# A change to a kernel

A Trainium2 kernel in raw Bass. Each change is traced through the code before it is run; then its result is given, and at the end why.

## The inputs

From the reference program:

~~~python
kernel_name = 'mk_xattn_ffn_d2_seqx_r4_84d180'
~~~

The reference program's inputs, by name, type and shape:

~~~text
x: float32 [2, 1024, 256]
ctx_1024: float32 [2, 154, 256]
mask_Bx1xSxS2_ik1: int32 [2, 1, 1024, 154]
L0_xattn_Wq: float32 [256, 256]
L0_xattn_Wk: float32 [256, 256]
L0_xattn_Wv: float32 [256, 256]
L0_ffn_w1: float32 [1024, 256]
L0_ffn_b1: float32 [1024]
L0_ffn_w2: float32 [256, 1024]
L0_ffn_b2: float32 [256]
L1_xattn_wq: float32 [256, 256]
L1_xattn_wk: float32 [256, 256]
L1_xattn_wv: float32 [256, 256]
L1_xattn_wo: float32 [256, 256]
L1_xattn_bq: float32 [256]
L1_xattn_bk: float32 [256]
L1_xattn_bv: float32 [256]
L1_xattn_bo: float32 [256]
L1_ffn_w1: float32 [1024, 256]
L1_ffn_b1: float32 [1024]
L1_ffn_w2: float32 [256, 1024]
L1_ffn_b2: float32 [256]
~~~

## The kernel

This version passes the check below. Parts that the changes do not touch are left out, as marked.

~~~python
from contextlib import ExitStack
import concourse.bass as bass
from concourse import mybir
ALU = mybir.AluOpType
ACT = mybir.ActivationFunctionType
AX_X = mybir.AxisListType.X
F32 = mybir.dt.float32
F32R = mybir.dt.float32r
BF16 = mybir.dt.bfloat16
F16 = mybir.dt.float16
F8 = mybir.dt.float8e4
I32 = mybir.dt.int32
U8 = mybir.dt.uint8
P = 128
B, S, D = 2, 1024, 256
NK = 154
KA = P
KR = NK - KA
H, HD = 16, 16
F = 1024
DC = D // P
FC = F // P
TB = 512
NBLK = B * S // TB
BPB = S // TB
TPB = TB // P
TPS = S // P
NT = B * S // P
HG = 4
# ... lines 30 to 35 stand in the diff
LN_EPS = 1e-5
Q_EPS = 1e-8
# ... lines 38 to 40 left out
def layers_kernel(nc, x, ctxT, maskT, ident, groupsel, wq0, wk0T, wv0T, w1_0, b1_0, w2_0, b2_0,
                  wq1T, wk1T, wv1T, wo1T, bq1, bk1, bv1, bo1, w1_1T, b1_1, w2_1T, b2_1, out):
    with ExitStack() as ctx:
        def sb(name, shape, dt=F32):
            return ctx.enter_context(nc.sbuf_tensor(name, shape, dt))
        def rounded_view(name, shape):
            with nc.sbuf_tensor(name, shape, F32R) as view:
                return view
        credits = {"pe": [], "act": [], "dve": [], "pool": [], "sp": []}
        credit_of = {}
        def sem(name):
            return ctx.enter_context(nc.semaphore(name))
        def ring(engine, name, n=1):
            s = sem(name)
# ... lines 55 to 57 left out
        def done(s, n):
            return n + credit_of.get(s.name, 0)
# ... lines 60 to 62 left out
        ps = ctx.enter_context(nc.psum_tensor("ps", [P, 8, 512], F32))
        x_sb = sb("x_sb", [P, NT, D])
        stage = sb("stage", [P, TPB, D])
# ... lines 66 to 71 stand in the diff
        shift_c = sb("shift_c", [P, 1])
        rn_c = sb("rn_c", [P, 1])
        ctx_sb = sb("ctx_sb", [P, DC, B * NK])
        big_r = rounded_view("big_r", [P, 8192])
        big = sb("big", [P, FC * B * S])
# ... lines 77 to 85 left out
        oT = big[:, 10240:12288].rearrange("p (g t) -> p g t", g=NG)
        attn = big[:, 12288:13312].rearrange("p (j d) -> p j d", j=TPB)
# ... lines 88 to 93 left out
        r2 = sb("r2", [P, 5024])
        wq0_sb = r2[:, 0:512].rearrange("p (c d) -> p c d", c=DC)
        wk0_sb = r2[:, 512:1024].rearrange("p (c d) -> p c d", c=DC)
        wv0_sb = r2[:, 1024:1536].rearrange("p (c d) -> p c d", c=DC)
        probs = r2[:, 0:616].rearrange("p (j n) -> p j n", j=TPB)
        k0T = r2[:, 1536:2152].rearrange("p (c n) -> p c n", c=DC)
        g0 = r2[:, 2152:2768].rearrange("p (c n) -> p c n", c=DC)
        v0a = r2[:, 2768:3280].rearrange("p (b d) -> p b d", b=B)
# ... lines 102 to 109 stand in the diff
        rinv = sb("rinv", [P, NT])
        r3 = sb("r3", [P, 4096])
        w1q = r3[:, 0:1024].bitcast(BF16).rearrange("p (m d) -> p m d", m=FC)
# ... lines 113 to 119 stand in the diff
        xnTh = rounded_view("xnTh", [P, DC, TB])
        xnT = sb("xnT", [P, DC, TB])
        xnTl = sb("xnTl", [P, DC, TB], F32R)
# ... lines 123 to 132 left out
        b2row = sb("b2row", [P, D])
        rowmax, xmax = sb("rowmax", [P, NT]), sb("xmax", [P, NT])
        sc = sb("sc", [P, 8])
        s1w, r1w, b1i = sb("s1w", [P, FC]), sb("r1w", [P, FC]), sb("b1i", [P, FC])
# ... lines 137 to 153 stand in the diff
        mask = sb("mask", [P, 2, B * S], U8)
        rden = sb("rden", [P, TPB, H])
        w1el = rounded_view("w1el", [P, DC, F])
# ... lines 157 to 160 left out
        d_k0, d_q0, d_f0, d_mask, d_l1, d_f1, stored = (
            sem(n) for n in ("d_k0", "d_q0", "d_f0", "d_mask", "d_l1", "d_f1", "stored"))
        d_x = [sem(f"d_x{blk}") for blk in range(NBLK)]
        passed = sem("passed")
        raw_zero, pool_const, dve_const = sem("raw_zero"), sem("pool_const"), sem("dve_const")
# ... lines 166 to 173 stand in the diff
                self.stats, self.mv = ring("dve", f"ln{n}_stats"), ring("dve", f"ln{n}_mv")
                self.nmean = ring("pool", f"ln{n}_nmean")
                self.var, self.rstd, self.nmr, self.xn = (sem(f"ln{n}_{s}") for s in ("var", "rstd", "nmr", "xn"))
# ... lines 177 to 180 left out
        a_nmax, a_rmax, a_rinv = sem("a_nmax"), sem("a_rmax"), sem("a_rinv")
# ... lines 182 to 184 left out
        s_chain, s_col, g_T, s_max, g_bc, s_in_ok, s_hid_ok, s_row_ok = (
            sem(n) for n in ("s_chain", "s_col", "g_T", "s_max", "g_bc", "s_in_ok", "s_hid_ok", "s_row_ok"))
        b_rn, b_rnd, b_T, b_xq, b_xqT = sem("b_rn"), sem("b_rnd"), sem("b_T"), sem("b_xq"), ring("act", "b_xqT", 2)
        b_mm, b_h = sem("b_mm"), ring("dve", "b_h", 2)
        c_rn, c_rnd, c_hqa, c_hqd, c_x2 = sem("c_rn"), sem("c_rnd"), sem("c_hqa"), sem("c_hqd"), ring("pool", "c_x2")
        c_mm, c_mul = ring("pe", "c_mm", 2 * TPB), ring("dve", "c_mul", TPB)
        q_mm, q_hi, q_lo, q_xb = ring("pe", "q_mm"), ring("act", "q_hi", 2), ring("dve", "q_lo", 2), sem("q_xb")
        t_qk, t_pv, t_OT, t_aT, t_op = (ring("pe", "t_" + n, c) for n, c in
                                        (("qk", UNITS), ("pv", NG), ("OT", TPB), ("aT", TPB), ("op", TPB)))
        t_exp, t_oT, t_aTe = ring("act", "t_exp", 2), ring("act", "t_oT", 2), sem("t_aTe")
        t_msk, t_rden = sem("t_msk"), sem("t_rden")
        t_attn, t_x3 = ring("dve", "t_attn", 1), ring("dve", "t_x3", 1)
        f_mm, f_h8 = ring("pe", "f_mm", 1), ring("act", "f_h8", 4)
        f_out = ring("pe", "f_out", 2 * TPB)
# ... lines 199 to 204 stand in the diff
            return first if isinstance(blk, int) and blk == 0 else 6
        def tiles(blk, j=0, n=1):
# ... lines 207 to 222 left out
        def norm_tile_stats(dve, ln, src, t, j):
            dve.wait_ge(ln.mv, done(ln.mv, t - j))
            held(dve)
            nc.vector.bn_stats(st[:, j, :], src[:, bass.ds(t, 1), :]).then_inc(ln.stats, 1)
# ... lines 227 to 258 left out
        def _(sp):
            chunks = "(c p) n -> p c n"
            def row(v):
                return v.rearrange("(a d) -> a d", a=1).partition_broadcast(P)
            def load_x(blk):
                sp.dma_start(x_sb[:, TPB * blk:TPB * (blk + 1), :],
                             x[TB * blk:TB * (blk + 1), :].rearrange("(t p) d -> p t d", p=P)).then_inc(d_x[blk], 16)
            sp.dma_start(ctx_sb[:], ctxT.rearrange(chunks, p=P)).then_inc(d_k0, 16)
            sp.dma_start(wk0_sb, wk0T.rearrange(chunks, p=P)).then_inc(d_k0, 16)
            load_x(0)
            sp.dma_start(wq0_sb, wq0.rearrange(chunks, p=P)).then_inc(d_q0, 16)
            sp.dma_start(wv0_sb, wv0T.rearrange(chunks, p=P)).then_inc(d_q0, 16)
            sp.dma_start(idf[:], ident).then_inc(d_q0, 16)
            sp.dma_start(gsel[:], groupsel).then_inc(d_q0, 16)
            for blk in range(1, NBLK):
                load_x(blk)
            sp.dma_start(w1raw, w1_0.rearrange("(m p) d -> p m d", p=P)).then_inc(d_f0, 16)
            sp.dma_start(w2raw, w2_0.rearrange("(c p) f -> p c f", p=P)).then_inc(d_f0, 16)
            sp.dma_start(b1c[:], b1_0).then_inc(d_f0, 16)
            sp.dma_start(b2row[:], row(b2_0)).then_inc(d_f0, 16)
            sp.dma_start(mraw[:, 0, :], maskT[0:KA, :]).then_inc(d_mask, 16)
            sp.wait_ge(raw_zero, 1)
            for j in range(HG):
                sp.dma_start(mraw[QD * j:QD * j + KR, 1, :], maskT[KA:NK, :]).then_inc(d_mask, 16)
            sp.dma_start(w2e, w2_1T.rearrange("(m p) d -> p m d", p=P)).then_inc(d_f1, 16)
# ... lines 284 to 290 stand in the diff
            sp.dma_start(b1e[:], b1_1).then_inc(d_f1, 16)
            sp.dma_start(b2erow[:], row(b2_1)).then_inc(d_f1, 16)
            out_v = out.rearrange("(t p) d -> p t d", p=P)
            with sp.Fori(0, NBLK) as blk:
                sp.wait_ge(f_y, done(f_y, TPB * blk + TPB))
                sp.dma_start(out_v[:, tiles(blk, 0, TPB), :], x3[:, tiles(blk, 0, TPB), :]).then_inc(stored, 16)
            sp.wait_ge(stored, 16 * NBLK)
        @block.tensor
        def _(pe):
            mm = nc.tensor.matmul
            give_credits(pe, "pe")
            def bank(k, n, m=P):
                return ps[0:m, k, 0:n]
# ... lines 304 to 309 left out
            pe.wait_ge(d_q0, 64)
# ... lines 311 to 333 left out
            def prob_turn(t, j):
# ... lines 335 to 337 left out
                nc.tensor.transpose(ps[0:KR, 4 + j % 2, P:2 * P], probs[:, j, KA:NK], idf[:]).then_inc(a_PT, 1)
            def values0(t, j):
                pe.wait_ge(a_probT, done(a_probT, t + 1))
                pe.wait_ge(a_x1, done(a_x1, t - 1))
                b = bass.ds(t // TPS, 1)
# ... lines 343 to 355 stand in the diff
                for k in range(DC):
                    mm(bank(6 + b, D), ctx_sb[:, k, b * NK:b * NK + KA], wv1_sb[:, k, :], start=(k == 0),
                       stop=(k == DC - 1))
                for k in range(DC):
                    last = mm(ps[:, 6 + b, D:2 * D], ctxr[:, b, k, :, :].rearrange("p h q -> p (h q)"), wv1_sb[:, k, :],
                              start=(k == 0), stop=(k == DC - 1))
                last.then_inc(v_mm, 1)
            def spread_max(n, at):
                pe.wait_ge(s_col, n)
                nc.tensor.transpose(ps[0:1, at, 0:P], sc[:, 0:1], idf[:]).then_inc(g_T, 1)
                pe.wait_ge(s_max, n)
                mm(ps[:, at, P:P + 1], ones_sb[0:1, :], sc[0:1, 1:2], start=True, stop=True).then_inc(g_bc, 1)
            pe.wait_ge(w_q, 2)
            pe.wait_ge(dve_const, 2)
            for c in range(DC):
                o = ps[:, 4 + c, :].bitcast(BF16)
# ... lines 372 to 378 stand in the diff
                last = mm(ps[:, 2, c * P:(c + 1) * P], ones_sb[:], diag2[:, c, :], start=True, stop=True)
# ... lines 380 to 424 left out
            def second(blk, ms=range(FC)):
# ... lines 426 to 438 left out
                for j in range(TPB):
                    mm(bank(4 + j, D), ones_sb[0:1, :], bqrow[0:1, :], start=False, stop=True,
                       skip_group_check=True).then_inc(c_mm, 1)
# ... lines 442 to 449 stand in the diff
                for n, (w, r, k) in enumerate(terms):
                    last = mm(bank(prep_bank(blk, 2) + g % 2, TB), w[:, k, g * P:(g + 1) * P], r[:, k, :],
                              start=(n == 0), stop=(n == len(terms) - 1))
                last.then_inc(q_mm, 1)
# ... lines 454 to 474 stand in the diff
                u0 = UNITS // 2 * half
                pe.wait_ge(t_msk, UNITS * blk + u0 + 3 + 2 * gg)
# ... lines 477 to 479 left out
                o = 4 + g % 2
# ... lines 481 to 503 stand in the diff
            def out_proj(j, blk):
                pe.wait_ge(t_aTe, TPB * blk + j + 1)
                for k in range(DC):
                    last = mm(ps[:, 7, D:2 * D], attnT[:, k, j * P:(j + 1) * P], wo1_sb[:, k, :],
                              start=(k == 0), stop=(k == DC - 1))
                last.then_inc(t_op, 1)
            def turn(j, blk):
                if blk == 0 and j == 0:
                    pe.wait_ge(b_h, done(b_h, FC * NBLK // 2))
                if j < 2 and blk > 1:
                    pe.wait_ge(t_attn, done(t_attn, TPB * (blk - 1)))
                    pe.wait_ge(t_x3, done(t_x3, TPB * (blk - 1)))
                norm_turn(pe, LN[2], TPB * blk + j, j, prep_bank(blk, 0))
            def attention(b, blk, first, last):
                for step, n in ((scores, 0), (out_turn, 0), (scores, 1), (attn_turn, 0), (out_turn, 1), (scores, 2),
                                (out_proj, 0), (scores, 3), (attn_turn, 1), (out_turn, 2), (scores, 4), (out_proj, 1),
# ... lines 520 to 526 stand in the diff
                        if not last:
# ... lines 528 to 541 stand in the diff
            def turn3(j, blk):
                norm_turn(pe, LN[3], TPB * blk + j, j)
# ... lines 544 to 561 left out
            pe.wait_ge(e_w2, 1)
            pe.wait_ge(e_lo, 1)
# ... lines 564 to 584 left out
        def _(act):
            give_credits(act, "act")
            act.wait_ge(p_k, 1)
            nc.scalar.copy(k0T, ps[:, 0:DC, 0:B * NK]).then_inc(p_ke, 1)
            act.wait_ge(p_v, 1)
            nc.scalar.copy(v0a, ps[:, 2:2 + B, 0:D]).then_inc(p_ve, 1)
            nc.scalar.copy(v0r[0:KR], ps[0:KR, 4:4 + B, 0:D]).then_inc(p_ve, 1)
            act.wait_ge(p_g, 1)
            nc.scalar.copy(g0, ps[:, 0:DC, 0:B * NK]).then_inc(p_ge, 1)
# ... lines 594 to 597 left out
            def copy0(t, j):
                act.wait_ge(LN[0].T, done(LN[0].T, t + 1))
                act.wait_ge(a_alpha, done(a_alpha, t + 1 - TPB))
                nc.scalar.copy(xnT[:, :, j * P:(j + 1) * P], turned(j)).then_inc(LN[0].xnT, 1)
            def prob(t, j):
                act.wait_ge(a_nmax, t + 1)
                act.wait_ge(a_PT, done(a_PT, t + 1 - TPB))
                nc.scalar.activation(probs[:, j, :], ps[:, 2 + j % 2, 0:NK], ACT.Exp, bias=nmax[:, bass.ds(t, 1)],
                                     accum_out=rsum[:, bass.ds(t, 1)]).then_inc(a_prob, 1)
            def prob_copy(t, j):
                act.wait_ge(a_PT, done(a_PT, t + 1))
                act.wait_ge(a_AV, done(a_AV, t + 1 - TPB))
                nc.scalar.copy(probT[:, j, 0, :], ps[:, 4 + j % 2, 0:P])
                nc.scalar.copy(probT[0:KR, j, 1, :], ps[0:KR, 4 + j % 2, P:2 * P]).then_inc(a_probT, 1)
            in_steps(act, ((apply0, 0), (copy0, 1), (prob, 3), (prob_copy, 4)))
# ... lines 613 to 619 stand in the diff
            act.wait_ge(LN[1].nmr, NBLK)
            for t in range(NT - TPB, NT):
                nc.scalar.activation(xn1[:, t, :], x_sb[:, t, :], ACT.Identity, bias=nmr[:, t:t + 1],
# ... lines 623 to 643 left out
            with act.Fori(0, NBLK) as blk:
                for m in range(MD, FC):
                    h = hid[:, m, bass.ds(TB * blk, TB)]
                    nc.scalar.activation(h, h, ACT.Copy, bias=RN, scale=sc2[:, m:m + 1]).then_inc(c_rn, 1)
                act.wait_ge(c_mm, done(c_mm, TPB * (blk - 1)))
                for m in range(PACT, FC):
                    act.wait_ge(c_rn, (FC - MD) * blk + m - MD + 1)
# ... lines 651 to 659 stand in the diff
                    act.wait_ge(LN[2].nmr, blk + 1)
# ... lines 661 to 667 stand in the diff
                act.wait_ge(t_pv, done(t_pv, NG * (blk - 1) + 2 * (u // (UNITS // 2)) + 2))
                nc.scalar.activation(exps[:, u], ps[:, 2 * (u % 2):2 * (u % 2) + 2, :], ACT.Exp, scale=HD ** -0.5,
                                     bias=shift_c[:]).then_inc(t_exp, 1)
            def group_copy(g, blk):
                act.wait_ge(t_pv, done(t_pv, NG * blk + g + 1))
                act.wait_ge(t_OT, done(t_OT, TPB * blk))
                nc.scalar.copy(oT[:, g, :], ps[:, 4 + g % 2, :]).then_inc(t_oT, 1)
            def out_copy(j, blk):
                act.wait_ge(t_aT, done(t_aT, TPB * blk + j + 1))
                act.wait_ge(t_op, done(t_op, TPB * (blk - 1) + j + 1))
                nc.scalar.copy(attnT[:, :, j * P:(j + 1) * P],
                               ps[:, 7, 0:D].rearrange("p (c t) -> p c t", c=DC)).then_inc(t_aTe, 1)
            def attention(blk, first, last):
                for step, n in ((exp, 0), (exp, 1), (out_copy, 0), (exp, 2), (exp, 3), (out_copy, 1), (apply, 0),
# ... lines 682 to 688 stand in the diff
                        if not last:
                            step(n, blk + 1)
                    elif not first:
                        step(n, blk - 1)
            act.wait_ge(LN[0].T, done(LN[0].T, NT))
            for j in range(TPB):
# ... lines 695 to 701 stand in the diff
                attention(blk, False, False)
            attention(NBLK - 1, False, True)
# ... lines 704 to 707 left out
            def xn3_hi(j, blk):
                act.wait_ge(LN[3].T, done(LN[3].T, TPB * blk + j + 1))
                nc.scalar.copy(xn3T[:, 0, :, bass.ds(P * (TPB * blk + j), P)], turned(j)).then_inc(LN[3].xnT, 1)
# ... lines 711 to 733 left out
        def _(pool):
# ... lines 735 to 756 left out
            for b in range(B):
                nc.gpsimd.tensor_copy(
                    ctxr[:, b, :, :, 0:KR],
                    ctx_sb[:, :, b * NK + KA:(b + 1) * NK].unsqueeze(2).broadcast_to((P, DC, HG, KR))).then_inc(k_ctxr, 1)
            for blk in range(2, NBLK):
                norm_rstd(pool, LN[0], blk)
            def apply1(blk):
                pool.wait_ge(LN[1].nmr, blk + 1)
                for t in range(TPB * blk, TPB * (blk + 1)):
                    nc.gpsimd.tensor_scalar(xn1[:, t, :], x_sb[:, t, :], rstd[:, t:t + 1], nmr[:, t:t + 1], ALU.mult,
                                            ALU.add).then_inc(LN[1].xn, 1)
            pool.wait_ge(w_sc, 1)
            for w, r, n in ((w1raw, rw1, FC), (w2raw, rw2, DC)):
                for m in range(n):
                    nc.gpsimd.tensor_scalar(w[:, m, :], w[:, m, :], r[:, m:m + 1], RN, ALU.mult, ALU.add).then_inc(w_rn, 1)
# ... lines 772 to 774 left out
            nc.gpsimd.tensor_scalar(w1q, w1raw, 1.0, -RN, ALU.mult, ALU.add).then_inc(w_q, 1)
            norm_rstd(pool, LN[1], 1)
            apply1(1)
            nc.gpsimd.tensor_scalar(w2q, w2raw, 1.0, -RN, ALU.mult, ALU.add).then_inc(w_q, 1)
            norm_rstd(pool, LN[1], 2)
# ... lines 780 to 798 stand in the diff
                nc.gpsimd.tensor_tensor(x_sb[:, tiles(blk, 0, TPB), :], x_sb[:, tiles(blk, 0, TPB), :], ymul[:],
                                        ALU.add).then_inc(c_x2, 1)
                norm_rstd(pool, LN[2], blk)
            def bias(blk):
                pool.wait_ge(LN[2].xn, TPB * blk + TPB)
                nc.gpsimd.tensor_tensor(x_sb[:, tiles(blk, 0, TPB), :], x_sb[:, tiles(blk, 0, TPB), :],
                                        bo1row[:].unsqueeze(1).broadcast_to((P, TPB, D)), ALU.add).then_inc(q_xb, 1)
            bias(0)
            bias(1)
            for g in range(NG):
                pool.wait_ge(t_qk, done(t_qk, UNITS * (BPB - 1) + last_unit(g) + 1))
# ... lines 810 to 814 left out
            nc.gpsimd.tensor_copy(w1eh[:], w1e_sb[:]).then_inc(e_hi, 1)
            pool.wait_ge(e_hi, 1)
            nc.gpsimd.tensor_tensor(w1el[:], w1e_sb[:], w1eh[:].bitcast(F32), ALU.subtract).then_inc(e_lo, 1)
# ... lines 818 to 821 left out
        def _(dve):
# ... lines 823 to 834 left out
            norm_stats0(0)
            norm_stats0(1)
            dve.wait_ge(d_q0, 64)
            nc.vector.tensor_copy(idb[:], idf[:]).then_inc(dve_const, 1)
            def neg_max(t, j):
                dve.wait_ge(a_alpha, done(a_alpha, t + 1))
                nc.vector.tensor_reduce(nmax[:, bass.ds(t, 1)], ps[:, 2 + j % 2, 0:NK], AX_X, ALU.max,
                                        negate=True).then_inc(a_nmax, 1)
            def add(t, j):
# ... lines 844 to 848 left out
                nc.vector.scalar_tensor_tensor(out=x_sb[:, tile, :], in0=ps[:, 6 + j % 2, 0:D], scalar=rinv[:, tile],
                                               in1=x_sb[:, tile, :], op0=ALU.mult, op1=ALU.add).then_inc(a_x1, 1)
# ... lines 851 to 857 left out
            def weights(n):
# ... lines 859 to 865 left out
                elif n == 4:
                    dve.wait_ge(w_abs, 4)
                    for sw in (sw1, sw2):
                        nc.vector.tensor_scalar(sw[:], sw[:], Q_EPS, 1.0 / 127.0, ALU.max, ALU.mult).then_inc(w_s, 1)
# ... lines 870 to 882 left out
            def spread_max(n, at, s):
                dve.wait_ge(g_T, n)
                nc.vector.tensor_reduce(sc[0:1, 1:2], ps[0:1, at, 0:P], AX_X, ALU.max).then_inc(s_max, 1)
# ... lines 886 to 892 stand in the diff
                                               op1=ALU.subtract).then_inc(k_lo, 1)
            def masks(k):
                nc.vector.tensor_scalar(mask[:, k, :], mraw[:, k, :], 0, None, ALU.not_equal).then_inc(m_ok, 1)
            dve.wait_ge(d_mask, 16 * (1 + HG))
# ... lines 897 to 903 left out
            for c in range(DC):
                nc.vector.tensor_scalar(diag2[:, c, :], idf[:], sw2[:, c:c + 1], None, ALU.mult).then_inc(w_diag, 1)
            spread_max(1, 3, 2)
            nc.vector.tensor_copy(sc[:, 6:7], sc[:, 2:3]).then_inc(s_in_ok, 1)
            def quantised_input(blk):
                dve.wait_ge(b_rnd if blk % 2 else b_rn, blk // 2 + 1)
                xb = slice(TPB * blk, TPB * (blk + 1))
                nc.vector.tensor_scalar(xq[:, xb, :], xn1[:, xb, :], -RN, 0.0, ALU.add, ALU.max).then_inc(b_xq, 1)
# ... lines 912 to 931 left out
            dve.wait_ge(m_ok, 2)
            dve.wait_ge(e_w2, 1)
            dve.wait_ge(b_xqT, done(b_xqT, 2))
            def hidden_max(pair, m):
                dve.wait_ge(b_mm, FC * pair + m + 1)
                nc.vector.tensor_scalar(
                    hid[:, m, 2 * TB * pair:2 * TB * (pair + 1)],
                    ps[:, 1 + 2 * (m % 2):3 + 2 * (m % 2), :].rearrange("p h t -> p (h t)"), b1i[:, m:m + 1],
                    -1.0e38, ALU.add, ALU.max, accum_out=hmx[:, m, pair:pair + 1]).then_inc(b_h, 1)
            def values_cache():
                dve.wait_ge(k_zero, 6 + HG)
                for b in range(B):
                    dve.wait_ge(v_mm, b + 1)
                    nc.vector.tensor_tensor(
                        vhead[:, b, :, 0:HD], ps[:, 6 + b, 0:D].rearrange("p (h d) -> p h d", d=HD),
                        bv1row[:].rearrange("p (h d) -> p h d", d=HD), ALU.add).then_inc(v_ev, 1)
# ... lines 948 to 956 stand in the diff
                    if pair == 1 and m == 1:
# ... lines 958 to 960 left out
            link(nc.vector.tensor_tensor(hm8[:], hm8[:], s1w[:], ALU.mult))
            nc.vector.tensor_reduce(sc[:, 0:1], hm8[:], AX_X, ALU.max).then_inc(s_col, 1)
            spread_max(2, 5, 4)
            nc.vector.tensor_scalar(sc2[:], s1w[:], sc[:, 5:6], None, ALU.mult).then_inc(s_hid_ok, 1)
# ... lines 965 to 967 left out
            def quantised(blk):
                for m in range(MD):
                    h = hid[:, m, bass.ds(TB * blk, TB)]
                    nc.vector.tensor_scalar(h, h, sc2[:, m:m + 1], RN, ALU.mult, ALU.add).then_inc(c_rnd, 1)
# ... lines 972 to 979 left out
            def scaled(blk):
                dve.wait_ge(c_x2, done(c_x2, blk))
                for j in range(TPB):
                    dve.wait_ge(c_mm, done(c_mm, TPB * blk + j + 1))
                    nc.vector.tensor_tensor(ymul[:, j, :], ps[:, 4 + j, 0:D], sw2row[:], ALU.mult).then_inc(c_mul, 1)
# ... lines 985 to 992 left out
            nc.vector.tensor_scalar(bqrow[:], bqrow[:], -RN, None, ALU.add).then_inc(s_row_ok, 1)
# ... lines 994 to 999 left out
            def xn_lo(j, blk):
                t = TPB * blk + j
                dve.wait_ge(LN[2].xnT, done(LN[2].xnT, t + 1))
# ... lines 1003 to 1011 stand in the diff
                dve.wait_ge(t_exp, done(t_exp, UNITS * blk + u + 1))
                nc.vector.scalar_tensor_tensor(
                    out=exps[:, u], in0=exps[:, u], scalar=CAP,
                    in1=mask[:, k, bass.ds(TB * blk, TB)].unsqueeze(1).broadcast_to((P, 2, TB)),
                    op0=ALU.min, op1=ALU.mult).then_inc(t_msk, 1)
            def norm_den(j, blk):
                o = ps[:, 6, :].rearrange("p (h q) -> p h q", q=QD)
                dve.wait_ge(t_OT, done(t_OT, TPB * blk + j + 1))
# ... lines 1020 to 1027 stand in the diff
                dve.wait_ge(t_op, done(t_op, TPB * blk + j + 1))
                nc.vector.tensor_tensor(x3[:, tiles(blk, j), :], x_sb[:, tiles(blk, j), :],
                                        ps[:, 7, D:2 * D].unsqueeze(1), ALU.add).then_inc(t_x3, 1)
            def stats(j, blk):
# ... lines 1032 to 1035 left out
            def attention(blk, first, last):
                for step, n in ((norm_den, 0), (masked, 0), (norm_den, 1), (masked, 1), (residual, 0), (masked, 2),
# ... lines 1038 to 1044 stand in the diff
                            stats2(NBLK - 1)
                    elif step in (xn_lo, query_lo):
# ... lines 1047 to 1050 left out
            for j in range(TPB):
# ... lines 1052 to 1058 stand in the diff
            with dve.Fori(1, NBLK - 1) as blk:
                attention(blk, False, False)
# ... lines 1061 to 1067 left out
            def result(blk):
                for j in range(TPB + 1):
                    if j < TPB:
# ... lines 1071 to 1073 left out
                        nc.vector.tensor_tensor(y16[:, j, :], ps[:, 6 + j % 2, 0:D], b2e16, ALU.add).then_inc(f_y16, 1)
                    if j:
                        dve.wait_ge(f_y16, done(f_y16, TPB * blk + j))
                        nc.vector.tensor_tensor(x3[:, tiles(blk, j - 1), :], x3[:, tiles(blk, j - 1), :],
                                                y16[:, j - 1, :].unsqueeze(1), ALU.add).then_inc(f_y, 1)
# ... lines 1079 to 1129 left out
~~~

## The check

Each version is built for the chip and then run in the instruction-level simulator with its race detector on. The run must end, and the outputs must be finite and agree with the reference within bounds. A version can fail by a data race, a semaphore race, a deadlock, NaN or inf, wrong values, a read of memory that it has not written, or a refusal by the build. The simulator fills memory that was never written with NaN and refuses most reads of bytes that still belong to an earlier tile. The race detector takes semaphore waits and drains, with what follows from them, as order. Queue order serves between TensorE's matmuls and transposes, except in the row-tile case below; on another engine it does not order a compute instruction's write after an earlier compute instruction's read, whatever the distance. It also counts as data races, when nothing orders them, two engines on one PSUM bank and 32-partition quadrant, reads included; two matmuls from different row tiles of one tiling mode into one bank and quadrant; and two Pool instructions in which different Q7 cores both read or both write the same 16 partitions, the cores being counted from each operand's start partition. A wait on an engine's compute instruction covers its earlier compute instructions. Most reads of SBUF or PSUM bytes last written under another tensor's name are refused, padding included.

## Change 1, to the kernel above

~~~diff
--- before.py
+++ after.py
@@ -30,6 +30,7 @@
 QD = P // HG
 NG = H // HG
 GF = HG * HD
+NQ = H * HD // P
 UNITS = 10
 MD = 3
 PACT = 5
@@ -66,6 +67,7 @@
         idf = sb("idf", [P, P])
         idb = sb("idb", [P, P], BF16)
         gsel = sb("gsel", [P, HG])
+        hsel = sb("hsel", [P, 2])
         ones_sb = sb("ones_sb", [P, P])
         mhalf = sb("mhalf", [P, TPB])
         minus = sb("minus", [P, TPB])
@@ -102,8 +104,8 @@
         v0r = r2[:, 3280:3792].rearrange("p (b d) -> p b d", b=B)
         probT = r2[:, 3792:4816].rearrange("p (j k t) -> p j k t", j=TPB, k=2)
         xqT = r2[:, 0:2048].bitcast(BF16).rearrange("p (c n) -> p c n", c=DC)
-        kh = r2[:, 2560:3792].rearrange("p (g n) -> p g n", g=NG)
-        kl = r2[:, 3792:5024].rearrange("p (g n) -> p g n", g=NG)
+        kh = r2[:, 2560:3176].rearrange("p (g n) -> p g n", g=NQ)
+        kl = r2[:, 3792:4408].rearrange("p (g n) -> p g n", g=NQ)
         ymul = r2[:, 0:1024].rearrange("p (j d) -> p j d", j=TPB)
         nmax = sb("nmax", [P, NT])
         rsum = sb("rsum", [P, NT])
@@ -113,7 +115,8 @@
         w2q = r3[:, 1024:2048].bitcast(BF16).rearrange("p (c f) -> p c f", c=DC)
         hq = r3[:].bitcast(BF16).rearrange("p (b m t) -> p b m t", b=2, m=FC)
         x3 = r3[:].rearrange("p (t d) -> p t d", t=NT)
-        qs = rounded_view("qs", [P, NG, TB])
+        qhl = rounded_view("qhl", [P, 2, NQ, TB])
+        qh, ql = qhl[:, 0], qhl[:, 1]
         r4 = sb("r4", [P, 2048])
         w1qT = r4[:, 0:1024].bitcast(BF16).rearrange("p (c f) -> p c f", c=DC)
         w2qT = sb("w2qT", [P, FC, D], BF16)
@@ -137,17 +140,17 @@
         hmx, hm8 = sb("hmx", [P, FC, 2]), sb("hm8", [P, FC])
         sc2 = sb("sc2", [P, FC])
         bqrow = sb("bqrow", [P, D])
-        wqh = rounded_view("wqh", [P, DC, NG * P])
+        wqh = sb("wqh", [P, DC, D], F32R)
         wk1_sb = sb("wk1_sb", [P, DC, NG * P])
-        wql = rounded_view("wql", [P, DC, NG * P])
+        wql = sb("wql", [P, DC, D], F32R)
         wq1_sb = sb("wq1_sb", [P, DC, NG * P])
         wv1_sb, wo1_sb = sb("wv1_sb", [P, DC, D]), sb("wo1_sb", [P, DC, D])
-        bq1c, bk1c = sb("bq1c", [P, NG]), sb("bk1c", [P, NG])
+        bq1c, bk1c = sb("bq1c", [P, NQ]), sb("bk1c", [P, NQ])
         bv1row, bo1row = sb("bv1row", [P, D]), sb("bo1row", [P, D])
         ctxr = sb("ctxr", [P, B, DC, HG, QD])
-        kha = sb("kha", [P, NG, HG, KA], F32R)
+        kha = sb("kha", [P, NG, KA], F32R)
         khr = sb("khr", [P, NG, HG, QD], F32R)
-        kla = sb("kla", [P, NG, HG, KA], F32R)
+        kla = sb("kla", [P, NG, KA], F32R)
         klr = sb("klr", [P, NG, HG, QD], F32R)
         vhead = sb("vhead", [P, B, H, QD])
         vpack = sb("vpack", [P, B, NG, HG, QD])
@@ -166,8 +169,8 @@
         p_k, p_v, p_g, p_ke, p_ve, p_ge = (sem("p_" + n) for n in ("k", "v", "g", "ke", "ve", "ge"))
         w_abs, w_s, w_sc, w_rn, w_q, w_T, w_ev, w_diag, w_row, w_rowe = (
             sem("w_" + n) for n in ("abs", "s", "sc", "rn", "q", "T", "ev", "diag", "row", "rowe"))
-        k_zero, k_ctxr, k_mm, k_hi, k_lo, k_pad, v_mm, v_ev, m_ok, e_w2, e_b2, e_hi, e_lo, wq_hi, wq_lo = (
-            sem(n) for n in ("k_zero", "k_ctxr", "k_mm", "k_hi", "k_lo", "k_pad", "v_mm", "v_ev", "m_ok", "e_w2", "e_b2",
+        k_zero, k_sel, k_ctxr, k_mm, k_hi, k_lo, k_pad, v_mm, v_ev, m_ok, e_w2, e_b2, e_hi, e_lo, wq_hi, wq_lo = (
+            sem(n) for n in ("k_zero", "k_sel", "k_ctxr", "k_mm", "k_hi", "k_lo", "k_pad", "v_mm", "v_ev", "m_ok", "e_w2", "e_b2",
                              "e_hi", "e_lo", "wq_hi", "wq_lo"))
         class Norm:
             def __init__(self, n, copier):
@@ -199,6 +202,10 @@
         f_y16, f_y = ring("dve", "f_y16", 2), ring("dve", "f_y", TPB)
         def held(eng):
             eng.sem_inc(passed, 1)
+        def once(w, k):
+            return w[:, k, :].rearrange("p (g r f) -> p g r f", r=2, f=GF)[:, :, 0, :]
+        def head_of(g, t):
+            return 2 * HG * (g // 2) + 2 * t + g % 2
         def last_unit(g):
             return UNITS // 2 * (g // 2) + 2 * (g % 2) + 2
         def prep_bank(blk, first):
@@ -284,7 +291,9 @@
             for w, s in ((wk1_sb, wk1T), (wv1_sb, wv1T), (wq1_sb, wq1T), (wo1_sb, wo1T)):
                 sp.dma_start(w[:], s.rearrange(chunks, p=P)).then_inc(d_l1, 16)
             for w, s in ((bq1c, bq1), (bk1c, bk1)):
-                sp.dma_start(w[:], s).then_inc(d_l1, 16)
+                for r in range(2):
+                    row64 = slice(GF * r, GF * (r + 1))
+                    sp.dma_start(w[row64, :], s[row64, r::2]).then_inc(d_l1, 16)
             for w, s in ((bv1row, bv1), (bo1row, bo1)):
                 sp.dma_start(w[:], row(s)).then_inc(d_l1, 16)
             sp.dma_start(w1e_sb[:], w1_1T.rearrange(chunks, p=P)).then_inc(d_f1, 16)
@@ -343,13 +352,13 @@
                 mm(bank(6 + j % 2, D), probT[:, j, 0, :], v0a[:, b, :], start=True, stop=False)
                 mm(bank(6 + j % 2, D), probT[0:KR, j, 1, :], v0r[0:KR, b, :], start=False, stop=True).then_inc(a_AV, 1)
             in_steps(pe, ((turn0, 1), (alpha, 2), (prob_turn, 4), (values0, 5)))
-            pe.wait_ge(d_l1, 128)
+            pe.wait_ge(d_l1, 160)
             pe.wait_ge(k_ctxr, B)
             pe.wait_ge(a_prob, done(a_prob, NT))
             pe.wait_ge(a_probT, done(a_probT, NT))
-            for g in range(NG):
+            for g in range(NQ):
                 for k in range(DC):
-                    last = mm(bank(g, B * NK), wk1_sb[:, k, g * P:(g + 1) * P], ctx_sb[:, k, :],
+                    last = mm(bank(g, B * NK), once(wk1_sb, k)[:, 2 * g:2 * g + 2, :], ctx_sb[:, k, :],
                               start=(k == 0), stop=(k == DC - 1))
                 last.then_inc(k_mm, 1)
             def values_projection(b):
@@ -372,7 +381,7 @@
                 for m in range(FC):
                     last = nc.tensor.transpose(o[:, m * P:(m + 1) * P], w1q[:, m, c * P:(c + 1) * P], idb[:])
             last.then_inc(w_T, 1)
-            pe.wait_ge(k_lo, NG)
+            pe.wait_ge(k_lo, NQ)
             spread_max(1, 3)
             pe.wait_ge(w_diag, DC)
             for c in range(DC):
@@ -442,8 +451,8 @@
             with pe.Fori(0, NBLK - 1) as blk:
                 second(blk)
             def queries(g, blk):
-                pe.wait_ge(q_hi, done(q_hi, NG * blk + g - 1))
-                pe.wait_ge(q_lo, done(q_lo, NG * blk + g - 1))
+                pe.wait_ge(q_hi, done(q_hi, NQ * blk + g - 1))
+                pe.wait_ge(q_lo, done(q_lo, NQ * blk + g - 1))
                 if g == 0:
                     pe.wait_ge(LN[2].xnTl, done(LN[2].xnTl, TPB * blk + TPB))
                 terms = [(w, r, k) for w, r in ((wqh, xnTh), (wqh, xnTl), (wql, xnTh)) for k in range(DC)]
@@ -454,21 +463,23 @@
             def scores(u, b, blk):
                 half, v = divmod(u, UNITS // 2)
                 pe.wait_ge(t_exp, done(t_exp, UNITS * blk + u - 1))
-                if u % (UNITS // 2) in (0, 1, 3):
-                    g_last = 2 * half + (1 if v in (0, 3) else 0)
-                    pe.wait_ge(q_lo, done(q_lo, NG * blk + g_last + 1))
-                    pe.wait_ge(k_pad, 4 * (NG * b + g_last) + 4)
+                if v == 0:
+                    pe.wait_ge(q_lo, done(q_lo, NQ * blk + half + 1))
+                    pe.wait_ge(k_pad, 2 * (HG + 1) * (NG * b + 2 * half + 2))
                 if blk == 0 and u == 1:
-                    pe.wait_ge(q_lo, done(q_lo, NG))
-                for h in range(2):
-                    if v == 0:
-                        g = 2 * half + h
-                        ks = [k[:, g, :, :].rearrange("p h q -> p (h q)") for k in (khr, klr)]
-                    else:
-                        g, head = 2 * half + (v - 1) // 2, 2 * ((v - 1) % 2) + h
-                        ks = [k[:, g, head, :] for k in (kha, kla)]
-                    for n, k in enumerate(ks):
-                        last = mm(bank(2 * (u % 2) + h, TB), k, qs[:, g, :], start=(n == 0), stop=(n == 1))
+                    pe.wait_ge(q_lo, done(q_lo, NQ))
+                at = 2 * (u % 2)
+                if v == 0:
+                    for h in range(2):
+                        keys = [k[:, 2 * half + h, :, :].rearrange("p h q -> p (h q)") for k in (khr, klr, khr)]
+                        for n, (k, q) in enumerate(zip(keys, (qh, qh, ql))):
+                            last = mm(bank(at + h, TB), k, q[:, half, :], start=(n == 0), stop=(n == 2))
+                else:
+                    g, head = 2 * half + (v - 1) // 2, 2 * ((v - 1) % 2)
+                    for n, (k, q) in enumerate(((kha, qh), (kla, qh), (kha, ql))):
+                        for h in range(2):
+                            row = slice(QD * (head + h), QD * (head + h + 1))
+                            last = mm(bank(at + h, TB), k[row, g, :], q[row, half, :], start=(n == 0), stop=(n == 2))
                 last.then_inc(t_qk, 1)
             def values(g, b, blk):
                 half, gg = divmod(g, 2)
@@ -481,23 +492,24 @@
                 mm(bank(o, TB), vpack[:, b, g, :, :].rearrange("p h q -> p (h q)"), exps[:, u0, gg, :],
                    start=True, stop=False, skip_group_check=True)
                 for j in range(HG):
-                    last = mm(ps[QD * j:QD * (j + 1), o, :], vhead[:, b, HG * g + j, :],
+                    last = mm(ps[QD * j:QD * (j + 1), o, :], vhead[:, b, head_of(g, j), :],
                               exps[:, u0 + 1 + 2 * gg + j // 2, j % 2, :], start=False, stop=(j == HG - 1),
                               skip_group_check=True, tile_position=(0, QD * j))
                 last.then_inc(t_pv, 1)
             def out_turn(j, blk):
                 if j == 0:
                     pe.wait_ge(t_oT, done(t_oT, NG * blk + NG))
-                    pe.wait_ge(q_lo, done(q_lo, NG * min(blk + 2, NBLK) - 1))
+                    pe.wait_ge(q_lo, done(q_lo, NQ * min(blk + 2, NBLK) - 1))
                 pe.wait_ge(t_attn, done(t_attn, TPB * blk + j))
                 for g in range(NG):
-                    last = nc.tensor.transpose(ps[:, 6, g * P:(g + 1) * P], oT[:, g, j * P:(j + 1) * P], idf[:])
+                    at = P * (2 * (g % 2) + g // 2)
+                    last = nc.tensor.transpose(ps[:, 6, at:at + P], oT[:, g, j * P:(j + 1) * P], idf[:])
                 last.then_inc(t_OT, 1)
             def attn_turn(j, blk):
                 pe.wait_ge(t_attn, done(t_attn, TPB * blk + j + 1))
                 pe.wait_ge(t_x3, done(t_x3, TPB * blk + j))
                 if j == 0:
-                    pe.wait_ge(q_lo, done(q_lo, NG * min(blk + 2, NBLK)))
+                    pe.wait_ge(q_lo, done(q_lo, NQ * min(blk + 2, NBLK)))
                 for c in range(DC):
                     last = nc.tensor.transpose(ps[:, 7, c * P:(c + 1) * P], attn[:, j, c * P:(c + 1) * P], idf[:])
                 last.then_inc(t_aT, 1)
@@ -520,7 +532,7 @@
                                 (out_turn, 3), (values, 0), (attn_turn, 2), (scores, 5), (out_proj, 2), (scores, 6),
                                 (attn_turn, 3), (scores, 7), (out_proj, 3), (values, 1), (turn, 0), (scores, 8),
                                 (turn, 1), (turn, 2), (scores, 9), (turn, 3), (values, 2), (queries, 0), (queries, 1),
-                                (values, 3), (queries, 2), (queries, 3)):
+                                (values, 3)):
                     if step in (scores, values):
                         step(n, b, blk)
                     elif step in (turn, queries):
@@ -528,14 +540,14 @@
                             step(n, blk + 1)
                     elif not first:
                         step(n, blk - 1)
-            pe.wait_ge(wq_lo, 1)
+            pe.wait_ge(wq_lo, DC)
             turn(0, 0)
             turn(1, 0)
             second(NBLK - 1, range(FC // 2))
             turn(2, 0)
             turn(3, 0)
             second(NBLK - 1, range(FC // 2, FC))
-            for g in range(NG):
+            for g in range(NQ):
                 queries(g, 0)
             for blk in range(NBLK):
                 attention(blk // BPB, blk, blk == 0, blk == NBLK - 1)
@@ -613,7 +625,7 @@
             act.wait_ge(d_f1, 64)
             nc.scalar.activation(w2e8[:], w2e, ACT.Copy, saturate=False).then_inc(e_w2, 1)
             act.wait_ge(a_AV, done(a_AV, NT))
-            for g in range(NG):
+            for g in range(NQ):
                 act.wait_ge(k_mm, g + 1)
                 nc.scalar.activation(kh[:, g, :].bitcast(F32R), ps[:, g, 0:B * NK], ACT.Identity,
                                      bias=bk1c[:, g:g + 1]).then_inc(k_hi, 1)
@@ -651,9 +663,9 @@
                     nc.scalar.activation(hq[:, bass.ds(blk % 2, 1), m, :], hid[:, m, bass.ds(TB * blk, TB)], ACT.Relu,
                                          bias=rn_c[:]).then_inc(c_hqa, 1)
             def query_hi(g, blk):
-                act.wait_ge(q_mm, done(q_mm, NG * blk + g + 1))
-                act.wait_ge(t_qk, done(t_qk, UNITS * (blk - 1) + last_unit(g) + 1))
-                nc.scalar.activation(qs[:, g, :], ps[:, prep_bank(blk, 2) + g % 2, :], ACT.Identity,
+                act.wait_ge(q_mm, done(q_mm, NQ * blk + g + 1))
+                act.wait_ge(t_qk, done(t_qk, UNITS * (blk - 1) + UNITS // 2 * (g + 1)))
+                nc.scalar.activation(qh[:, g, :], ps[:, prep_bank(blk, 2) + g % 2, :], ACT.Identity,
                                      bias=bq1c[:, g:g + 1]).then_inc(q_hi, 1)
             def apply(j, blk):
                 if j == 0:
@@ -661,7 +673,7 @@
                 norm_apply(act, LN[2], x_sb, TPB * blk + j, j)
             def xn_hi(j, blk):
                 act.wait_ge(LN[2].T, done(LN[2].T, TPB * blk + j + 1))
-                act.wait_ge(q_mm, done(q_mm, NG * blk))
+                act.wait_ge(q_mm, done(q_mm, NQ * blk))
                 nc.scalar.copy(xnTh[:, :, j * P:(j + 1) * P], turned(j, prep_bank(blk, 0))).then_inc(LN[2].xnT, 1)
             def exp(u, blk):
                 act.wait_ge(t_qk, done(t_qk, UNITS * blk + u + 1))
@@ -682,7 +694,7 @@
                                 (exp, 4), (group_copy, 0), (out_copy, 2), (apply, 1), (exp, 5), (exp, 6),
                                 (out_copy, 3), (apply, 2), (exp, 7), (group_copy, 1), (xn_hi, 0), (apply, 3),
                                 (exp, 8), (xn_hi, 1), (xn_hi, 2), (exp, 9), (xn_hi, 3), (group_copy, 2),
-                                (query_hi, 0), (query_hi, 1), (group_copy, 3), (query_hi, 2), (query_hi, 3)):
+                                (query_hi, 0), (query_hi, 1), (group_copy, 3)):
                     if step in (exp, group_copy):
                         step(n, blk)
                     elif step in (apply, xn_hi, query_hi):
@@ -695,7 +707,7 @@
                 apply(j, 0)
             for j in range(TPB):
                 xn_hi(j, 0)
-            for g in range(NG):
+            for g in range(NQ):
                 query_hi(g, 0)
             attention(0, True, False)
             with act.Fori(1, NBLK - 1) as blk:
@@ -780,19 +792,28 @@
             apply1(2)
             norm_rstd(pool, LN[1], 3)
             def heads_keys(g, b):
-                for parts, src in (((kha, khr), kh), ((kla, klr), kl)):
-                    for k, at, n in ((parts[0], b * NK, KA), (parts[1], b * NK + KA, KR)):
-                        nc.gpsimd.tensor_tensor(
-                            k[:, g, :, 0:n], src[:, g, at:at + n].unsqueeze(1).broadcast_to((P, HG, n)),
-                            gsel[:].unsqueeze(2).broadcast_to((P, HG, n)), ALU.mult).then_inc(k_pad, 1)
+                at, half = b * NK, hsel[:, g % 2:g % 2 + 1]
+                for main, rest, src in ((kha, khr, kh), (kla, klr, kl)):
+                    nc.gpsimd.tensor_scalar(main[:, g, :], src[:, g // 2, at:at + KA], half, 1.0, ALU.mult,
+                                            ALU.mult).then_inc(k_pad, 1)
+                    for t in range(HG):
+                        q = slice(QD * t, QD * (t + 1))
+                        nc.gpsimd.tensor_scalar(rest[q, g, t, 0:KR], src[q, g // 2, at + KA:at + NK], half[q], 1.0,
+                                                ALU.mult, ALU.mult).then_inc(k_pad, 1)
             pool.wait_ge(d_q0, 64)
+            nc.gpsimd.tensor_tensor(hsel[:], gsel[:, 0:2], gsel[:, 2:4], ALU.add).then_inc(k_sel, 1)
+            pool.wait_ge(k_sel, 1)
             for g in range(NG):
-                pool.wait_ge(k_lo, g + 1)
+                pool.wait_ge(k_lo, g // 2 + 1)
                 heads_keys(g, 0)
-            pool.wait_ge(k_mm, NG)
-            nc.gpsimd.tensor_copy(wqh[:], wq1_sb[:]).then_inc(wq_hi, 1)
-            pool.wait_ge(wq_hi, 1)
-            nc.gpsimd.tensor_tensor(wql[:], wq1_sb[:], wqh[:].bitcast(F32), ALU.subtract).then_inc(wq_lo, 1)
+            pool.wait_ge(k_mm, NQ)
+            for k in range(DC):
+                nc.gpsimd.tensor_copy(wqh[:, k, :].rearrange("p (g f) -> p g f", f=GF), once(wq1_sb, k)).then_inc(wq_hi, 1)
+            for k in range(DC):
+                pool.wait_ge(wq_hi, k + 1)
+                nc.gpsimd.tensor_tensor(
+                    wql[:, k, :].rearrange("p (g f) -> p g f", f=GF), once(wq1_sb, k),
+                    wqh[:, k, :].bitcast(F32).rearrange("p (g f) -> p g f", f=GF), ALU.subtract).then_inc(wq_lo, 1)
             pool.wait_ge(LN[1].xn, NT)
             with pool.Fori(0, NBLK) as blk:
                 pool.wait_ge(c_mul, done(c_mul, TPB * blk + TPB))
@@ -886,7 +907,7 @@
                 dve.wait_ge(g_bc, n)
                 link(nc.vector.tensor_scalar(sc[:, s:s + 1], ps[:, at, P:P + 1], Q_EPS, 1.0 / 255.0, ALU.max, ALU.mult))
                 link(nc.vector.reciprocal(sc[:, s + 1:s + 2], sc[:, s:s + 1]))
-            for g in range(NG):
+            for g in range(NQ):
                 dve.wait_ge(k_hi, g + 1)
                 nc.vector.scalar_tensor_tensor(out=kl[:, g, :].bitcast(F32R), in0=ps[:, g, 0:B * NK],
                                                scalar=bk1c[:, g:g + 1], in1=kh[:, g, :], op0=ALU.add,
@@ -948,9 +969,10 @@
                     for j in range(HG):
                         q = slice(QD * j, QD * (j + 1))
                         nc.vector.tensor_tensor(
-                            vpack[q, b, :, j, 0:HD],
-                            ps[q, 6 + b, D:2 * D].rearrange("p (g h d) -> p g h d", h=HG, d=HD)[:, :, j, :],
-                            bv1row[q].rearrange("p (g h d) -> p g h d", h=HG, d=HD)[:, :, j, :], ALU.add).then_inc(v_ev, 1)
+                            vpack[q, b, :, j, 0:HD].rearrange("p (g u) d -> p g u d", u=2),
+                            ps[q, 6 + b, D:2 * D].rearrange("p (g t u d) -> p g t u d", t=HG, u=2, d=HD)[:, :, j],
+                            bv1row[q].rearrange("p (g t u d) -> p g t u d", t=HG, u=2, d=HD)[:, :, j], ALU.add
+                        ).then_inc(v_ev, 1)
             for pair in range(NBLK // 2):
                 for m in range(FC):
                     hidden_max(pair, m)
@@ -1003,9 +1025,9 @@
                 nc.vector.tensor_tensor(xnTl[:, :, j * P:(j + 1) * P], turned(j, prep_bank(blk, 0)),
                                         xnTh[:, :, j * P:(j + 1) * P].bitcast(F32), ALU.subtract).then_inc(LN[2].xnTl, 1)
             def query_lo(g, blk):
-                dve.wait_ge(q_hi, done(q_hi, NG * blk + g + 1))
-                nc.vector.scalar_tensor_tensor(out=qs[GF:P, g, :], in0=ps[GF:P, prep_bank(blk, 2) + g % 2, :],
-                                               scalar=bq1c[GF:P, g:g + 1], in1=qs[GF:P, g, :].bitcast(F32), op0=ALU.add,
+                dve.wait_ge(q_hi, done(q_hi, NQ * blk + g + 1))
+                nc.vector.scalar_tensor_tensor(out=ql[:, g, :], in0=ps[:, prep_bank(blk, 2) + g % 2, :],
+                                               scalar=bq1c[:, g:g + 1], in1=qh[:, g, :].bitcast(F32), op0=ALU.add,
                                                op1=ALU.subtract).then_inc(q_lo, 1)
             def masked(u, blk):
                 k = 1 if u % (UNITS // 2) == 0 else 0
@@ -1020,8 +1042,10 @@
                 nc.vector.reciprocal(rden[:, j, :], o[:, :, HD]).then_inc(t_rden, 1)
                 dve.wait_ge(t_rden, TPB * blk + j + 1)
                 dve.wait_ge(t_aT, done(t_aT, TPB * (blk - 1) + j + 1))
-                nc.vector.tensor_tensor(attn[:, j, :].rearrange("p (h d) -> p h d", d=HD), o[:, :, 0:HD],
-                                        rden[:, j, :].unsqueeze(2).broadcast_to((P, H, HD)), ALU.mult).then_inc(t_attn, 1)
+                nc.vector.tensor_tensor(attn[:, j, :].rearrange("p (t u d) -> p u t d", u=2, d=HD),
+                                        o[:, :, 0:HD].rearrange("p (u t) d -> p u t d", u=2),
+                                        rden[:, j, :].rearrange("p (u t) -> p u t", u=2).unsqueeze(3).broadcast_to(
+                                            (P, 2, H // 2, HD)), ALU.mult).then_inc(t_attn, 1)
             def residual(j, blk):
                 if j == 0:
                     dve.wait_ge(q_xb, blk + 1)
@@ -1038,7 +1062,7 @@
                                 (norm_den, 2), (masked, 3), (residual, 1), (norm_den, 3), (masked, 4), (residual, 2),
                                 (masked, 5), (masked, 6), (residual, 3), (masked, 7), (xn_lo, 0), (stats, 0),
                                 (xn_lo, 1), (masked, 8), (xn_lo, 2), (stats, 1), (xn_lo, 3), (masked, 9),
-                                (query_lo, 0), (stats, 2), (query_lo, 1), (query_lo, 2), (query_lo, 3), (stats, 3)):
+                                (query_lo, 0), (stats, 2), (query_lo, 1), (stats, 3)):
                     if step is masked:
                         step(n, blk)
                         if first and n == 4:
@@ -1052,7 +1076,7 @@
                 xn_lo(j, 0)
             stats2(NBLK - 2)
             scaled(NBLK - 1)
-            for g in range(NG):
+            for g in range(NQ):
                 query_lo(g, 0)
             attention(0, True, False)
             dve.wait_ge(LN[2].nmr, NBLK)
~~~

### Trace

1. The hunks in order.
   - NQ = 16·16/128 = 2 is added, with `hsel` [P,2].
   - `kh` and `kl` shrink to 616 words each.
   - `qs` becomes `qhl`, split into `qh` and `ql`.
   - `wqh` and `wql` become own tensors; `bq1c` and `bk1c` become [P,2]; `kha` and `kla` become [P,4,128].
   - Semaphore `k_sel` and helpers `once` and `head_of` are added.
   - Bias loads double, and the `d_l1` target becomes 160.
   - PE: key projection, `queries`, `scores`, `values` and `out_turn` are re-indexed; `wq_lo` waits for DC.
   - ACT and DVE: NG becomes NQ; `vpack`, `attn` and `query_lo` are reordered.
   - Pool: `heads_keys` is rewritten, `hsel` is built, and the wq split is done per k.

2. Space and aliases. `rounded_view` frees its slot at once, so the next tensor shares it. `qhl` is 2·2·512·4 = 8192 bytes over `r4` (2048·4 = 8192), the size `qs` had. `wqh` and `wql` add 2 KiB each; `kha` and `kla` fall from 8 KiB to 2 KiB each. The total falls. `kh` at 2560:3176 and `kl` at 3792:4408 lie within their former ranges, and `act.wait_ge(a_AV, done(a_AV, NT))` precedes the first `kh` write.

3. Does the bias DMA count hold? Four weights, four half-bias loads and two rows make ten, so 160, matching `pe.wait_ge(d_l1, 160)`. `s[row64, r::2]` puts column 2·gq+r at rows 64r, feature 128·gq+64r+f. That agrees with `once`, which keeps one of two repeats of 64. Each such row is two strided elements, which is slow but legal by the Trainium skill's DMA page.

4. Head indexing. The former `gsel[:, j]` marks 16-row block j of each 64-row repeat. Columns 0+2 and 1+3 therefore mark the even and odd 16-row blocks of every 32-row tile. Row tile t of group `half` holds heads 8·half+2t and 8·half+2t+1, and `head_of(3,2)` = 8+4+1 = 13 agrees. `vpack`, the bank-6 order `2*(g%2)+g//2` and the `(t u d)` store in `attn` follow the same map: g = 1, t = 0 lands at slot (u=1, t=0), hence head 1.

5. `scores` and row tiles. v = 1 uses rows 0:32 into bank `at` and 32:64 into `at+1`. Could two row tiles meet in one bank? Within a unit each bank sees one row tile. Unit u+2 reuses the banks only after `pe.wait_ge(t_exp, done(t_exp, UNITS*blk+u-1))`, counted after exp of the older unit, and exp itself waited on `t_qk`. v = 4, h = 1 starts at row 96; the tensor engine page allows 0, 32, 64 and 96. PE is closed here.

6. Semaphore counts. `heads_keys` gives 2·(1+4) = 10 increments per g. For b = 0, half = 0, PE wants 10·2 = 20, reached after g = 1. For b = 1, half = 1 it wants 80, the final total. `k_lo` at g//2+1 gives 1, 1, 2, 2 out of 2. `q_mm`, `q_hi` and `q_lo` advance by 2 per block. In `query_hi` of g = 1, `UNITS*(blk-1)+10` covers all units that read `qh[:,1]`. Refilling keys for b = 1 waits on `last_unit`, which still names each g's last reader. No cycle shows.

7. Off-diagonal `khr` and `klr`. Formerly all four blocks of all partitions were written; now only `rest[q, g, t, 0:KR]` with q the t-th quadrant is. The v = 0 matmul reads the whole of `khr[:, g]`. Is the remainder zeroed? The memsets counted by `k_zero` are in left-out lines, so this stays undecided and is not charged.

8. Query-weight split. Both `wqh` copies carry `wq_hi`; each subtract waits k+1 and PE waits for 2. `wq1_sb` is no longer overlaid. All these operands start at partition 0. `hsel` is written, then `pool.wait_ge(k_sel, 1)` precedes its first read.

9. The new Pool operands with offset starts. For g = 0 the queue runs `nc.gpsimd.tensor_scalar(main[:, g, :], src[:, g // 2, at:at + KA], half, ...)` from partition 0, over 128 partitions. Then for t = 0..3 it runs `rest[q, g, t, 0:KR], src[q, g // 2, ...], half[q]` from partitions 0, 32, 64 and 96. The check counts cores from each operand's start. In the first instruction partitions 32–47 belong to core 2. In the t = 1 instruction, starting at 32, the same partitions belong to core 0.

10. Are these two ordered? Between them stand only `.then_inc(k_pad, 1)` and the Python loop; no Pool instruction waits on `k_pad`, and the only waits are `k_lo` before each g. For g = 0 the wait `pool.wait_ge(k_lo, 1)` comes before all ten. The GPSIMD page of the Trainium skill states that consecutive Pool instructions are no barrier between the Q7 cores. So core 0 and core 2 both read partitions 32–47 of `kh`, and of `hsel` at the very same bytes: `half` for all 128 rows, then `half[q]` for rows 32–63.

11. Might disjoint bytes save it? The `kh` columns do differ (0:128 against 128:154) and the outputs are different tensors. The check names the same 16 partitions, however, not the same bytes, and reads as well as writes. At t = 2 core 0 takes 64–79 against core 4, and at t = 3 it takes 96–111 against core 6. The subsequent `main` write for `kla` repeats the clash from the other side. Formerly every operand of `heads_keys` began at partition 0, so each core kept its own rows.

12. Weighing. Indices, counts, banks and space close. The undecided item is the zeroing of `khr`. The printed clash in `heads_keys` between full-height and quadrant Pool instructions has no wait in between, on every schedule, and is met before any score matmul. The expected outcome is a data race reported among the Pool instructions; what could overturn it is a detector that spares such overlapping reads.

Verdict before the run: it fails with a data race (chance of passing: 25 in 100).

### Result

The version was refused by the build.

~~~text
ValueError: Your last dimension for bq1 ap.ap=[[2, 128]] isn't contiguous! This results in O(n) DMAs for 1 element each. Fix or silence with `dma_start(..., allow_slow_non_contiguous=True)` or `with nc.allow_non_contiguous_dma(reason=...)`, which add [1, 1] padding
  line 1151, in kernel: layers_kernel(nc, *aps, out)
  line 265, in layers_kernel: @block.sync
  line 296, in _: sp.dma_start(w[row64, :], s[row64, r::2]).then_inc(d_l1, 16)
~~~

## Trying a fix

The build refuses the bias load at line 296 because the source pattern for `bq1`, `[[2, 128]]`, has a step of 2 in its last dimension. The source has four columns, so `s[row64, r::2]` has 64 rows of step 4 with two elements of step 2, which merge into 128 single elements of step 2. The change's `sp.dma_start(w[row64, :], s[row64, r::2])` set this off; step 3 called the pattern slow but legal. `bk1` takes the same line. A repair must read contiguous rows and still give column g source column 2g for the low 64 rows and 2g+1 for the high ones. Loading all four columns, with the low half shifted right by one in a five-column tile, puts both at column 2g+1. The four bias readers then use that column, and no instruction or semaphore is added.

~~~diff
--- before.py
+++ after.py
@@ -146,5 +146,5 @@
         wq1_sb = sb("wq1_sb", [P, DC, NG * P])
         wv1_sb, wo1_sb = sb("wv1_sb", [P, DC, D]), sb("wo1_sb", [P, DC, D])
-        bq1c, bk1c = sb("bq1c", [P, NQ]), sb("bk1c", [P, NQ])
+        bq1c, bk1c = sb("bq1c", [P, NG + 1]), sb("bk1c", [P, NG + 1])
         bv1row, bo1row = sb("bv1row", [P, D]), sb("bo1row", [P, D])
         ctxr = sb("ctxr", [P, B, DC, HG, QD])
@@ -294,5 +294,5 @@
                 for r in range(2):
                     row64 = slice(GF * r, GF * (r + 1))
-                    sp.dma_start(w[row64, :], s[row64, r::2]).then_inc(d_l1, 16)
+                    sp.dma_start(w[row64, 1 - r:1 - r + NG], s[row64, :]).then_inc(d_l1, 16)
             for w, s in ((bv1row, bv1), (bo1row, bo1)):
                 sp.dma_start(w[:], row(s)).then_inc(d_l1, 16)
@@ -629,5 +629,5 @@
                 act.wait_ge(k_mm, g + 1)
                 nc.scalar.activation(kh[:, g, :].bitcast(F32R), ps[:, g, 0:B * NK], ACT.Identity,
-                                     bias=bk1c[:, g:g + 1]).then_inc(k_hi, 1)
+                                     bias=bk1c[:, 2 * g + 1:2 * g + 2]).then_inc(k_hi, 1)
             act.wait_ge(LN[1].nmr, NBLK)
             for t in range(NT - TPB, NT):
@@ -667,5 +667,5 @@
                 act.wait_ge(t_qk, done(t_qk, UNITS * (blk - 1) + UNITS // 2 * (g + 1)))
                 nc.scalar.activation(qh[:, g, :], ps[:, prep_bank(blk, 2) + g % 2, :], ACT.Identity,
-                                     bias=bq1c[:, g:g + 1]).then_inc(q_hi, 1)
+                                     bias=bq1c[:, 2 * g + 1:2 * g + 2]).then_inc(q_hi, 1)
             def apply(j, blk):
                 if j == 0:
@@ -911,5 +911,5 @@
                 dve.wait_ge(k_hi, g + 1)
                 nc.vector.scalar_tensor_tensor(out=kl[:, g, :].bitcast(F32R), in0=ps[:, g, 0:B * NK],
-                                               scalar=bk1c[:, g:g + 1], in1=kh[:, g, :], op0=ALU.add,
+                                               scalar=bk1c[:, 2 * g + 1:2 * g + 2], in1=kh[:, g, :], op0=ALU.add,
                                                op1=ALU.subtract).then_inc(k_lo, 1)
             def masks(k):
@@ -1028,5 +1028,5 @@
                 dve.wait_ge(q_hi, done(q_hi, NQ * blk + g + 1))
                 nc.vector.scalar_tensor_tensor(out=ql[:, g, :], in0=ps[:, prep_bank(blk, 2) + g % 2, :],
-                                               scalar=bq1c[:, g:g + 1], in1=qh[:, g, :].bitcast(F32), op0=ALU.add,
+                                               scalar=bq1c[:, 2 * g + 1:2 * g + 2], in1=qh[:, g, :].bitcast(F32), op0=ALU.add,
                                                op1=ALU.subtract).then_inc(q_lo, 1)
             def masked(u, blk):
~~~

Each load now reads whole four-element rows, and the count stays at ten loads, 160. Only columns 1 and 3 are read; both are written on all 128 partitions, so the unwritten corners do no harm. The two tiles grow by three words each. The build should get past the bias loads, but the refusal hid everything after it: the unordered full-height and quadrant Pool instructions of steps 9 to 11 remain, and the zeroing of `khr` is undecided. Those weigh against a pass. Chance of passing: 22 in 100.

The patched version was refused by the build.

~~~text
AssertionError: matmul: the stationary operand (lhsT) lowers to [[1024, 128], [128, 2], [1, 64]], which must be a [K, M] pattern with exactly one free dimension (got 3 dims including the partition dim); slice or rearrange lhsT so its free dims merge (the compiler back end: "RHS AP can only have one free dimension")
  line 1151, in kernel: layers_kernel(nc, *aps, out)
  line 307, in layers_kernel: @block.tensor
  line 361, in _: last = mm(bank(g, B * NK), once(wk1_sb, k)[:, 2 * g:2 * g + 2, :], ctx_sb[:, k, :],
~~~

### A second try, on top of the first

The first fault is gone: the build passes the bias loads and now refuses line 361, which that fault hid. The stationary operand `once(wk1_sb, k)[:, 2 * g:2 * g + 2, :]` is `[[1024, 128], [128, 2], [1, 64]]`. `once` keeps 64 of every 128 columns, so its two runs do not merge, and one free dimension is allowed. A repair must give each matmul one 64-column run. Two column tiles do so, writing partitions 0:64 and 64:128 of the same bank, with no new copy or load. The other `once` operands feed Pool instructions. Steps 9 to 11 name the next fault, the `heads_keys` clash of quadrant and full-height Pool operands. That is mended too: a block mask, summed from `idf` on the vector engine before `k_lo`, makes `rest` one full-height product, four `k_pad` increments per g.

~~~diff
--- before.py
+++ after.py
@@ -69,4 +69,5 @@
         gsel = sb("gsel", [P, HG])
         hsel = sb("hsel", [P, 2])
+        bsel = sb("bsel", [P, HG, 2])
         ones_sb = sb("ones_sb", [P, P])
         mhalf = sb("mhalf", [P, TPB])
@@ -358,7 +359,9 @@
             pe.wait_ge(a_probT, done(a_probT, NT))
             for g in range(NQ):
-                for k in range(DC):
-                    last = mm(bank(g, B * NK), once(wk1_sb, k)[:, 2 * g:2 * g + 2, :], ctx_sb[:, k, :],
-                              start=(k == 0), stop=(k == DC - 1))
+                for r in range(2):
+                    for k in range(DC):
+                        last = mm(ps[GF * r:GF * (r + 1), g, 0:B * NK],
+                                  wk1_sb[:, k, P * (2 * g + r):P * (2 * g + r) + GF], ctx_sb[:, k, :],
+                                  start=(k == 0), stop=(k == DC - 1), tile_position=(0, GF * r))
                 last.then_inc(k_mm, 1)
             def values_projection(b):
@@ -466,5 +469,5 @@
                 if v == 0:
                     pe.wait_ge(q_lo, done(q_lo, NQ * blk + half + 1))
-                    pe.wait_ge(k_pad, 2 * (HG + 1) * (NG * b + 2 * half + 2))
+                    pe.wait_ge(k_pad, 4 * (NG * b + 2 * half + 2))
                 if blk == 0 and u == 1:
                     pe.wait_ge(q_lo, done(q_lo, NQ))
@@ -797,8 +800,7 @@
                     nc.gpsimd.tensor_scalar(main[:, g, :], src[:, g // 2, at:at + KA], half, 1.0, ALU.mult,
                                             ALU.mult).then_inc(k_pad, 1)
-                    for t in range(HG):
-                        q = slice(QD * t, QD * (t + 1))
-                        nc.gpsimd.tensor_scalar(rest[q, g, t, 0:KR], src[q, g // 2, at + KA:at + NK], half[q], 1.0,
-                                                ALU.mult, ALU.mult).then_inc(k_pad, 1)
+                    nc.gpsimd.tensor_tensor(
+                        rest[:, g, :, 0:KR], src[:, g // 2, at + KA:at + NK].unsqueeze(1).broadcast_to((P, HG, KR)),
+                        bsel[:, :, g % 2].unsqueeze(2).broadcast_to((P, HG, KR)), ALU.mult).then_inc(k_pad, 1)
             pool.wait_ge(d_q0, 64)
             nc.gpsimd.tensor_tensor(hsel[:], gsel[:, 0:2], gsel[:, 2:4], ALU.add).then_inc(k_sel, 1)
@@ -858,4 +860,6 @@
             dve.wait_ge(d_q0, 64)
             nc.vector.tensor_copy(idb[:], idf[:]).then_inc(dve_const, 1)
+            nc.vector.tensor_reduce(bsel[:].rearrange("p t u -> p (t u)"), idf[:].rearrange("p (b r) -> p b r", r=HD),
+                                    AX_X, ALU.add)
             def neg_max(t, j):
                 dve.wait_ge(a_alpha, done(a_alpha, t + 1))
~~~

Each key matmul now has one 64-column run, and the two tiles share no quadrant of the bank. In `heads_keys` every operand starts at partition 0, and the mask also writes the off-diagonal zeros that step 7 left open. `k_lo` comes after the reduction on the vector queue, so its wait covers `bsel`. The `k_pad` targets become 8, 16, 24 and 32. The risks are the row-tiled score matmuls, which no run has reached, and left-out lines that could assume other counts. Chance of passing: 57 in 100.

The patched version passed the check.

The run confirms that the build accepts the patched version and that the check passes; it was not run on a chip. The two patches together cure both refusals. Each "A repair must" in the tries is too strict: the first message itself offers `allow_slow_non_contiguous=True`, and a compact copy of the key weights, as `wqh` is of the query weights, would give one 128-column run. It gives up the single 128-column key projection for two 64-column ones, and the quadrant-only `rest` writes. No run tested the `heads_keys` mask alone or printed a race, so "the next fault" in the second try rests on the trace, not on a message.

## Why change 1 failed

Two rules of the builder decide the case, both taken from its messages. In raw Bass a DMA source may not have a strided last dimension, as `s[row64, r::2]` has, unless the slow form is expressly allowed, and a matmul's stationary operand, DoubleRow aside, must lower to exactly one free dimension besides the partitions.

Before the change both were kept. The biases were loaded whole by `sp.dma_start(w[:], s)`, and the key projection took the contiguous slice `wk1_sb[:, k, g * P:(g + 1) * P]`. Removing the repeats by strided views broke each rule in turn. The first refusal ended the build before the tensor block was traced, so the second appeared only once the loads were mended.

On a chip. The build refuses this version, so no program exists and nothing reaches a chip.

The trace in hindsight. Step 3 went wrong. It had the deciding line, `s[row64, r::2]`, and closed it as "slow but legal by the Trainium skill's DMA page". That page warns that a strided last dimension lowers to one descriptor per element and advises rearranging it; a warning about cost is not the builder's acceptance.

Step 3 also used `once`, to check the layout of the biases, and no step asked what shape it gives the key projection's stationary operand. Writing out that operand's steps and counts would have shown the two free dimensions that the second message refuses.

Steps 9 to 12 built the forecast on Pool instructions starting at different quadrants. That hazard is real, but a refused build never reaches the detector, so step 12 predicted the wrong kind of failure. The patched version lacks it: every operand in `heads_keys` starts at partition 0.

To carry over. When a change adds a stepped or repeated slice to a DMA or to a matmul's stationary operand, write out its steps and counts and ask whether the builder accepts that pattern before tracing anything later; "slow" on a skill page does not mean accepted.
